# A change to a kernel

A Trainium2 kernel in raw Bass. Each change is traced through the code before it is run; then its result is given, and at the end why.

## The inputs

From the reference program:

~~~python
kernel_name = 'mk_conv_seq_d4_conv_nchw128_r2_a26876'
~~~

The reference program's inputs, by name, type and shape:

~~~text
x: float32 [4, 64, 32, 32]
L0_conv_w1: float32 [64, 64]
L0_conv_b1: float32 [64]
L0_conv_w2: float32 [64, 64]
L0_conv_b2: float32 [64]
L0_conv_w3: float32 [64, 64]
L0_conv_b3: float32 [64]
L0_conv_wd1: float32 [64, 64]
L0_conv_bd1: float32 [64]
L0_conv_wd2: float32 [64, 64]
L0_conv_bd2: float32 [64]
L0_conv_alpha: float32 []
L1_conv_w1: float32 [64, 64, 3, 3]
L1_conv_alpha1: float32 [1]
L1_conv_gamma1: float32 [64]
L1_conv_beta1: float32 [64]
L1_conv_w2: float32 [64, 64, 3, 3]
L1_conv_alpha2: float32 [1]
L1_conv_gamma2: float32 [64]
L1_conv_beta2: float32 [64]
L2_conv_w1: float32 [64, 64, 3, 3]
L2_conv_w2: float32 [64, 64, 3, 3]
L2_conv_gamma1: float32 [64]
L2_conv_beta1: float32 [64]
L2_conv_mean1: float32 [64]
L2_conv_var1: float32 [64]
L2_conv_gamma2: float32 [64]
L2_conv_beta2: float32 [64]
L2_conv_mean2: float32 [64]
L2_conv_var2: float32 [64]
L3_conv_w1: float32 [16, 64]
L3_conv_g1: float32 [16]
L3_conv_b1: float32 [16]
L3_conv_x_min: float32 [16, 4]
L3_conv_x_max: float32 [16, 4]
L3_conv_y_min: float32 [16, 4]
L3_conv_y_max: float32 [16, 4]
L3_conv_g2: float32 [64]
L3_conv_b2: float32 [64]
~~~

## The kernel

This version passes the check below. Parts that the changes do not touch are left out, as marked.

~~~python
from contextlib import ExitStack
import concourse.bass as bass
# ... lines 3 to 8 stand in the diff
NB, C, H, W = 4, 64, 32, 32
S2 = W // 2
# ... lines 11 to 18 stand in the diff
QN, QP = -4.0, 3.0
LEVELS = 15.0
LSQ_G = float((C * C * 9 * QP) ** -0.5)
(P_B1, P_B2, P_B3, P_BD1, P_BD2, P_ALPHA, P_LA, P_L1G, P_L1B, P_L2G, P_L2B, P_L2M, P_L2V, P_G1, P_BT1,
# ... lines 23 to 29 left out
WARM = 10
RELU_DVE = (0, 8)
DIRECT = 3
D_AFTER = 5
# ... lines 34 to 47 stand in the diff
    uses = [("C", 0), ("B", 0)]
    for b in range(NB):
        for t in range(JT):
            uses.append(("S", b * JT + t))
# ... lines 52 to 56 left out
def build(nc, x, wa, wconv, par, cst, out):
# ... lines 58 to 64 left out
    with ExitStack() as ctx:
        def sb(name, shape, dt=F32):
            return ctx.enter_context(nc.sbuf_tensor(name, [128] + shape, dt))
        def sem(name):
            return ctx.enter_context(nc.semaphore(name))
        def sems(name, n):
            return [sem(f"{name}{i}") for i in range(n)]
# ... lines 72 to 81 stand in the diff
        wraw = sb("wraw", [4, NA + NBW])
        wtmp = sb("wtmp", [2, NA + NBW])
        w1f = sb("w1f", [OC])
        w1p = sb("w1p", [3, OC], BF16)
# ... lines 86 to 118 left out
        def sa(name, shape, dt=F32):
            return att.enter_context(nc.sbuf_tensor(name, [128] + shape, dt))
# ... lines 121 to 151 left out
        y2 = sb("y2", [NB, HALF])
        y3 = sb("y3", [NB, HALF])
        tmp = sb("tmp", [2, HALF])
        tmpo = sb("tmpo", [2, HALF])
        x15 = sb("x15", [NB, HALF])
        q_in = sb("q_in", [2, HALF], BF16)
        xi = sb("xi", [NB, HALF], BF16)
        hs = sb("hs", [HALF])
        hblk = sb("hblk", [OC, 128])
        edge_buf = [rows_w[:].rearrange("q o n -> q (o n)")] + [box_t[:, i, :] for i in range(3)]
        xf, fo, ts = (box_t[:, i, :].rearrange("q (o n) -> q o n", o=OC) for i in range(3))
        ps = ctx.enter_context(nc.psum_tensor("ps", [128, 8, 512], F32))
        def slot(u):
# ... lines 165 to 182 stand in the diff
        c_hi, c_top, c_res, c_mid, c_lo = (sem(n) for n in ("c_hi", "c_top", "c_res", "c_mid", "c_lo"))
        par_in, wa_in, cst_in, wconv_in = (sem(n) for n in ("par_in", "wa_in", "cst_in", "wconv_in"))
        w_sum, w_fold, w_parts, biases = (sem(n) for n in ("w_sum", "w_fold", "w_parts", "biases"))
        warm_zero, w_half, first_ready, first_act, bhalf_ready = (sem(n) for n in (
            "warm_zero", "w_half", "first_ready", "first_act", "bhalf_ready"))
        wsrc_in, edge_sum, edge_clip = sem("wsrc_in"), sem("edge_sum"), sem("edge_clip")
        act_step, d_done = sem("act_step"), sem("d_done")
# ... lines 190 to 200 stand in the diff
        ev_var, ev_sqrt, ev_ready = sem("ev_var"), sem("ev_sqrt"), sem("ev_ready")
        bn_mv, bn_avg, bn_var, bn_sqrt, bn_ready = (sems(n, 2) for n in (
            "bn_mv", "bn_avg", "bn_var", "bn_sqrt", "bn_ready"))
        sum_ready = sem("sum_ready")
        q_relu, q_int, q_ready = sem("q_relu"), sem("q_int"), sem("q_ready")
        x15_ready, xi_ready = sem("x15_ready"), sem("xi_ready")
        h_raw, h_mv, h_avg, h_var, h_vavg, h_ve, h_sqrt, h_ab, h_ready = (sem(n) for n in (
            "h_raw", "h_mv", "h_avg", "h_var", "h_vavg", "h_ve", "h_sqrt", "h_ab", "h_ready"))
        tr_ready, hblk_act, hblk_dve = sem("tr_ready"), sem("hblk_act"), sem("hblk_dve")
        t_ready, ts_act, f_ready = sem("t_ready"), sem("ts_act"), sem("f_ready")
        xt_ready, xf_ready = sem("xt_ready"), sem("xf_ready")
        f_stat, f_avg, f_sqr, f_vavg, f_ve, f_sqrt, f_bias, f_scale, f_add, f_out = (sem(n) for n in (
            "f_stat", "f_avg", "f_sqr", "f_vavg", "f_ve", "f_sqrt", "f_bias", "f_scale", "f_add", "f_out"))
# ... lines 214 to 220 stand in the diff
            sp.dma_start(xd[0:64, 0, :], x[:, 0:HW]).then_inc(x_in[0], 16)
            sp.dma_start(xd[64:128, 0, :], x[:, 0:HW]).then_inc(x_in[0], 16)
            sp.dma_start(consts[:], cst).then_inc(cst_in, 16)
# ... lines 224 to 235 left out
        def _(pe):
            mm = nc.tensor.matmul
            pe.wait_ge(warm_zero, 1)
            for _ in range(WARM):
                mm(ps[:, 6, :], warm[:, 0:128], warm, start=True, stop=True)
            def project_first(kind):
                o = slot((kind, 0))
                w0 = 0 if kind == "B" else 128
                for h in range(2):
                    cols = slice(512 * h, 512 * h + 512)
                    mm(o[:, cols], whalf[:, w0:w0 + 128], xd[:, 0, cols], start=True, stop=True)\
                        .then_inc(first_ready, 1)
            def wait_slot(n):
                if n >= 3:
                    if n < 5:
                        pe.wait_ge(first_act, 2 * (n - 2))
                    elif uses[n - 3][0] == "D":
# ... lines 253 to 255 left out
            def project(n, kind, b):
# ... lines 257 to 260 left out
                elif b == 1:
# ... lines 262 to 264 left out
                if kind == "D":
                    if b == 0:
                        pe.wait_ge(w_half, 3)
                    for t in range(JT):
                        cols = slice(128 * t, 128 * t + 128)
                        v = o[:, 64 * t:64 * t + 64]
                        if b < PLAIN:
                            last = mm(v, xd[:, b, cols], whalf[:, 320:384], start=True, stop=True)
                            continue
                        mm(v, x12[:, b - PLAIN, cols], w11[:, 320:384], start=True, stop=False)
                        mm(v, x12[:, b - PLAIN, cols], w22[:, 320:384], start=False, stop=False)
                        last = mm(v, x13[:, b - PLAIN, cols], w31[:, 320:384], start=False, stop=True)
                    last.then_inc(d_ready, 1)
                    return
                w0 = 0 if kind == "B" else 128
                for h in range(2):
                    cols = slice(512 * h, 512 * h + 512)
                    if b < PLAIN:
                        last = mm(o[:, cols], whalf[:, w0:w0 + 128], xd[:, b, cols], start=True, stop=True)
                        continue
                    mm(o[:, cols], w11[:, w0:w0 + 128], x12[:, b - PLAIN, cols], start=True, stop=False)
                    mm(o[:, cols], w22[:, w0:w0 + 128], x12[:, b - PLAIN, cols], start=False, stop=False)
                    last = mm(o[:, cols], w31[:, w0:w0 + 128], x13[:, b - PLAIN, cols], start=False, stop=True)
                last.then_inc(bc_ready, 1)
            def scores(n, g):
# ... lines 290 to 293 left out
                elif g == DIRECT or t == 0:
# ... lines 295 to 297 left out
                if g < DIRECT:
                    for h in range(2):
                        cols = slice(512 * h, 512 * h + 512)
                        last = mm(slot(("S", g))[:, cols], bhalf[:, 128 * g:128 * g + 128], c32[:, cols],
                                  start=True, stop=True)
                    last.then_inc(s_ready, 1)
                    return
                o = slot(("S", g))
                j = slice(128 * t, 128 * t + 128)
                for w, m in ((b11, c12), (b22, c12), (b31, c13)):
                    for h in range(2):
                        last = mm(o[:, 512 * h:512 * h + 512], w[:, b % 2, j], m[:, b % 2, 512 * h:512 * h + 512],
                                  start=w is b11, stop=w is b31)
                last.then_inc(s_ready, 1)
            def values(g):
                b, t = divmod(g, JT)
                y = ps[:, 6 + b % 2, :]
                if t == 0:
# ... lines 316 to 319 left out
                    for n, (w, m) in enumerate(terms):
                        for p in range(2):
                            mm(y[64 * p:64 * p + 64, :], w[:, 256:320], m[:, 512 * p:512 * p + 512],
                               start=n == 0, stop=False)
                pe.wait_ge(dz_ready, g + 1)
                for p in range(2):
                    last = mm(y[64 * p:64 * p + 64, :], dz[:, g % 4, :], probs[:, g % 3, 512 * p:512 * p + 512],
                              start=False, stop=t == JT - 1)
                last.then_inc(pv_done, 1)
# ... lines 329 to 333 left out
            mm(ps[:, 7, 0:64], wsrc[0:64, 0:128], wsp[0:64, 256:320], start=True, stop=True)
            mm(ps[:, 7, 64:128], b3b[0:64, :], wsp[0:64, 256:320], start=True, stop=True).then_inc(w_fold, 1)
            for n, (kind, i) in enumerate(uses):
                if n < 2:
                    continue
                if kind == "S":
                    scores(n, i)
                    if i >= LAG:
# ... lines 342 to 379 stand in the diff
                pe.wait_ge(bn_mv[k], 1)
# ... lines 381 to 409 stand in the diff
                col = xi[:, b, :].rearrange("q (r s) -> q r s", s=S2)[:, :, s]
                pick = ident_bf[:].rearrange("q (p o x) -> q p o x", p=2, x=BOX)
                for x_ in range(BOX):
                    last = mm(ps[32 * x_:32 * x_ + 32, BANKS[1][b], 32 * s:32 * s + 32], col, pick[:, :, :, x_],
                              start=True, stop=True)
                return last
            def bottleneck(b):
                pe.wait_ge(xi_ready, b + 1)
                for i in range(3):
                    last = mm(ps[32 * b:32 * b + 32, H_BANK, :], wp[:, i, :], xi[:, b, :], start=i == 0, stop=i == 2)
                return last
            def residuals(b, h):
                for s in range(8 * h, 8 * h + 8):
# ... lines 423 to 433 stand in the diff
            residuals(1, 0)
            residuals(1, 1)
            pe.wait_ge(h_mv, 1)
            mm(ps[:, AVG_BANK, 0:2], consts[:, K_AVG8:K_AVG8 + 128], hmv[:], start=True, stop=True).then_inc(h_avg, 1)
            keep_busy(3, BANKS[0][3])
            pe.wait_ge(h_var, 1)
            mm(ps[:, HT_BANK, 0:1], consts[:, K_AVG8:K_AVG8 + 128], h_v[:], start=True, stop=True).then_inc(h_vavg, 1)
            residuals(2, 0)
            residuals(2, 1)
            keep_busy(3, BANKS[0][3])
            pe.wait_ge(h_ready, 1)
            for sq in range(4):
                cols = slice(128 * sq, 128 * sq + 128)
                last = mm(ps[:, HT_BANK, cols], hs[:, cols], consts[:, K_ID:K_ID + 128], start=True, stop=True)
            last.then_inc(tr_ready, 1)
            residuals(3, 0)
            residuals(3, 1)
            keep_busy(2, BANKS[0][3])
# ... lines 452 to 455 left out
            def box_rows(g):
                pe.wait_ge(xf_ready, g + 1)
                for o in range(4 * g, 4 * g + 4):
                    last = mm(ps[:, BANKS[1][g], 128 * (o % 4):128 * (o % 4) + 128], hblk[:, o, :], rows_w[:, o, :],
                              start=True, stop=True)
                last.then_inc(t_ready, 1)
            def box_columns(g):
                pe.wait_ge(ts_act, g + 1)
                for o in range(4 * g, 4 * g + 4):
                    for x_ in range(BOX):
                        last = mm(ps[32 * x_:32 * x_ + 32, BANKS[0][g], 128 * (o % 4):128 * (o % 4) + 128],
                                  ts[:, o, 32 * x_:32 * x_ + 32],
                                  cols_blk[:, BOX * o + x_].rearrange("q b j -> q (b j)"), start=True, stop=True)
                last.then_inc(f_ready, 1)
# ... lines 470 to 478 left out
            avg, means, variances = consts[:, K_AVGQ:K_AVGQ + 128], ps[:, BANKS[1][0], 0:OC], ps[:, BANKS[1][1], 0:OC]
            mm(means, avg, st2[:, :, 1], start=True, stop=False)
            mm(means, avg, st2[:, :, 4], start=False, stop=True).then_inc(f_avg, 1)
            mm(variances, avg, st2[:, :, 2], start=True, stop=False)
            mm(variances, avg, st2[:, :, 5], start=False, stop=False)
            pe.wait_ge(f_sqr, 1)
            mm(variances, avg, f_sq[:, :, 0], start=False, stop=False)
            mm(variances, avg, f_sq[:, :, 1], start=False, stop=True).then_inc(f_vavg, 1)
        @block.scalar
        def _(act):
# ... lines 489 to 491 left out
            def run(o, i, f, **kw):
                return nc.scalar.activation(o, i, f, **kw)
            def x_first(b):
                act.wait_ge(x_in[b], 32)
                run(x13[:, b - PLAIN, :], xd[:, b, :], ACT.Copy).then_inc(x_cast, 1)
            def first_out(kind, h):
                cols = slice(512 * h, 512 * h + 512)
                act.wait_ge(first_ready, 1 + h + 2 * (kind == "B"))
                o = slot((kind, 0))[:, cols]
                if kind == "C":
                    act.wait_ge(biases, 2)
                    run(c32[:, cols], o, ACT.Identity, bias=nb2[:], scale=-1.0).then_inc(first_act, 1)
                else:
                    run(b32[:, cols], o, ACT.Identity, bias=parm[:, P_B1:P_B1 + 1]).then_inc(first_act, 1)
            def b_out(b):
                act.wait_ge(b_res, b)
                act.wait_ge(bc_ready, 2 * b - 1)
                run(b32[:], slot(("B", b)), ACT.Identity, bias=parm[:, P_B1:P_B1 + 1]).then_inc(act_step, 1)
                act.wait_ge(act_step, act_after[("B", b)])
                run(b11[:, b % 2, :], b32[:], ACT.Copy).then_inc(b_hi, 1)
            def b_repeat(b):
                run(b31[64:128, b % 2, :], b32[64:128, :], ACT.Copy).then_inc(b_rep, 1)
            def c_out(b):
                act.wait_ge(c_res, b)
                act.wait_ge(bc_ready, 2 * b)
                run(c32[:], slot(("C", b)), ACT.Identity, bias=nb2[:], scale=-1.0).then_inc(act_step, 1)
            def c_repeat(b):
                act.wait_ge(act_step, act_after[("C", b)])
                run(c12[0:64, b % 2, :], c32[0:64, :], ACT.Copy).then_inc(c_top, 1)
            def exponentials(g):
                act.wait_ge(max_ready, g + 1)
                if g >= 3:
                    act.wait_ge(pv_done, g - 2)
# ... lines 525 to 531 stand in the diff
                image_out(0, b, ps[:, 6 + b % 2, :], ACT.Identity, bias=bd[:])
            act.wait_ge(warm_zero, 1)
            run(zsum[:, 0:1], warm[:, 0:1], ACT.Exp)
# ... lines 535 to 540 left out
            run(c12[0:64, 0, :], c32[0:64, :], ACT.Copy).then_inc(c_top, 1)
            run(b11[:, 0, :], b32[:], ACT.Copy).then_inc(b_hi, 1)
            run(b31[64:128, 0, :], b32[64:128, :], ACT.Copy).then_inc(b_rep, 1)
            for kind, i in uses:
# ... lines 545 to 560 left out
                if i == NB * JT - 3:
                    act.wait_ge(wconv_in, 16)
                    run(wraw[:, 2:4, 0:512], wraw[:, 2:4, 0:512], ACT.Tanh).then_inc(tanh_done, 1)
            block0_out(NB - 1)
            act.wait_ge(ev_var, 1)
            run(ev_rstd[:], ev_var_r[:], ACT.Sqrt).then_inc(ev_sqrt, 1)
            act.wait_ge(bn_var[0], 1)
            run(bn_rstd[:, 0:1], bn_recip[:, 0:1], ACT.Sqrt).then_inc(bn_sqrt[0], 1)
            act.wait_ge(bn_ready[0], 2)
            for b in range(NB):
                image_out(1, b, ps[:, BANKS[0][b], :], ACT.Relu, bias=bn_b[:, 0:1], scale=bn_a[:, 0:1])
            act.wait_ge(cols_ready, 1)
            for b in range(NB):
                run(cols_blk[:, :, b, :], box_t[:, 2, :].rearrange("q (k j) -> q k j", j=W), ACT.Copy,
                    scale=consts[:, K_MASK + b:K_MASK + b + 1]).then_inc(cols_placed, 1)
            act.wait_ge(bn_var[1], 1)
            run(bn_rstd[:, 1:2], bn_recip[:, 1:2], ACT.Sqrt).then_inc(bn_sqrt[1], 1)
            act.wait_ge(bn_ready[1], 2)
            act.wait_ge(ev_ready, 1)
            def inner(b):
                act.wait_ge(conv_done[2], b + 1)
# ... lines 582 to 602 stand in the diff
                    .then_inc(x15_ready, 1)
            outer_out(0)
            outer_out(1)
            outer_out(2)
            scaled(0)
            inner(0)
# ... lines 609 to 618 stand in the diff
                act.wait_ge(xt_ready, 2 * (b + 1))
                run(xf[:, :, 32 * b:32 * b + 32], ps[:, BANKS[1][b], :].rearrange("q (j o) -> q o j", o=OC), ACT.Copy,
                    scale=1.0 / LEVELS).then_inc(xf_ready, 1)
            def rows_out(g):
                act.wait_ge(t_ready, g + 1)
                run(ts[:, 4 * g:4 * g + 4, :].rearrange("q o n -> q (o n)"), ps[:, BANKS[1][g], :], ACT.Copy)\
# ... lines 625 to 628 left out
            run(h_rstd[:], h_recip[:], ACT.Sqrt).then_inc(h_sqrt, 1)
            act.wait_ge(h_ab, 2)
            run(hs[:].rearrange("q (s r) -> q r s", r=H), ps[:, H_BANK, :].rearrange("q (r s) -> q r s", s=S2),
                ACT.Relu, bias=h_b[:], scale=h_a[:]).then_inc(h_ready, 1)
            x_out(2)
            act.wait_ge(hblk_zero, 1)
            act.wait_ge(tr_ready, 1)
            for q in range(2):
                rows = slice(32 * q, 32 * q + 32)
                run(hblk[rows, :, rows], ps[rows, HT_BANK, :].rearrange("q (m o) -> q o m", o=OC), ACT.Copy)\
# ... lines 639 to 643 left out
            run(f_rstd[:], f_recip[:], ACT.Sqrt).then_inc(f_sqrt, 1)
            act.wait_ge(f_bias, 1)
            for o in range(OC):
                if o not in RELU_DVE:
                    act.wait_ge(f_add, o + 1)
                    run(fo[:, o, :], fo[:, o, :], ACT.Relu, bias=f_b[:, o:o + 1]).then_inc(f_out, 1)
        @block.vector
        def _(dve):
            V = nc.vector
            links = [0]
            def link(ins):
                links[0] += 1
# ... lines 656 to 670 stand in the diff
            V.tensor_scalar(nb2[:], parm[:, P_B2:P_B2 + 1], -1.0, None, ALU.mult).then_inc(biases, 1)
            V.tensor_tensor(bd[:], parm[:, P_BD1:P_BD1 + 1], parm[:, P_BD2:P_BD2 + 1], ALU.add).then_inc(biases, 1)
            V.tensor_copy(b3b, parm[:, P_B3:P_B3 + 1].to_broadcast([128, 128])).then_inc(w_sum, 1)
# ... lines 674 to 683 left out
            def weight_parts():
                dve.wait_ge(w_fold, 1)
                alpha = parm[:, P_ALPHA:P_ALPHA + 1]
                link(V.tensor_scalar(wsp[:, 320:384], ps[:, 7, 0:64], alpha, None, ALU.mult))
                link(V.tensor_scalar(brow[:], ps[:, 7, 64:128], alpha, None, ALU.mult))
# ... lines 689 to 691 left out
                link(V.tensor_tensor(wr[:], wsp[:], w11[:], ALU.subtract))
                V.tensor_copy(w22[:], wr[:]).then_inc(w_parts, 1)
                dve.wait_ge(w_parts, 2)
                V.tensor_tensor(w31[0:64, :], wr[0:64, :], w22[0:64, :], ALU.subtract).then_inc(w_parts, 1)
# ... lines 696 to 714 left out
            def normalise(g):
# ... lines 716 to 719 left out
                if t == 0:
                    dve.wait_ge(d_done, b + 1)
                if g >= 4:
# ... lines 723 to 755 stand in the diff
                link(V.tensor_tensor(lsq[:], la, lsq_t[:], ALU.subtract))
                link(V.tensor_tensor(lsq[:], lsq_t[:], lsq[:], ALU.add))
                link(V.reciprocal(lsq_r[:], lsq[:]))
# ... lines 759 to 762 left out
            def lsq_round(k):
                dve.wait_ge(wconv_in, 16)
                dve.wait_ge(wq_zero, 1)
                w = wtmp[:, k, :]
                link(V.tensor_scalar(w, wraw[:, k, :], lsq_r[:, k:k + 1], QP, ALU.mult, ALU.min))
                link(V.tensor_scalar(w, w, QN, MAGIC, ALU.max, ALU.add))
                V.tensor_scalar(wq[:, k, 0:3, :], w[:, 0:NA].rearrange("q (a n) -> q a n", n=128), MAGIC, None,
                                ALU.subtract).then_inc(wq_ready[k], 3)
# ... lines 771 to 777 stand in the diff
                    .then_inc(wmax_part, 1)
            def tanh_scale():
                dve.wait_ge(wmax_done, 1)
                link(V.tensor_scalar(wden[:], wmax_all[:], 2.0, None, ALU.mult))
                link(V.reciprocal(wden[:], wden[:]))
            def tanh_weights(k):
                n = NA + 128
                w = wtmp[:, k - 2, 0:n]
                dve.wait_ge(wq_ready[k - 2], 5)
                link(V.tensor_scalar(w, wraw[:, k, 0:n], wden[:, k - 2:k - 1], 0.5, ALU.mult, ALU.add))
                link(V.tensor_scalar(w, w, LEVELS, MAGIC, ALU.mult, ALU.add))
                V.tensor_scalar(wq[:, k, 0:3, :], w[:, 0:NA].rearrange("q (a n) -> q a n", n=128), MAGIC,
                                LEVELS / 2, ALU.subtract, ALU.subtract).then_inc(wq_ready[k], 3)
# ... lines 791 to 800 stand in the diff
                V.tensor_scalar(v, v, 0.0, 1.0, ALU.max, ALU.min).then_inc(edge_clip, 1)
            def half_of_b():
                dve.wait_ge(first_act, 3)
# ... lines 804 to 807 left out
            for kind, i in uses:
# ... lines 809 to 828 left out
                if b + 2 < NB:
                    if t == (5 if b == 0 else 0):
                        x_top_copy(b + 2)
# ... lines 832 to 843 stand in the diff
                    lsq_round(0)
                if i == 16:
                    lsq_side(0)
                if i == 25:
                    lsq_round(1)
                if i == 26:
                    lsq_side(1)
# ... lines 851 to 861 stand in the diff
                c = slice(k, k + 1)
                avg = ps[:, BANKS[1 - k][0], 0:2]
                V.bn_aggr(mv[:, k, :], st[:, k].rearrange("q b n -> q (b n)")).then_inc(bn_mv[k], 1)
                dve.wait_ge(bn_avg[k], 1)
                dve.wait_ge(bn_mv[k], 1)
                link(V.tensor_tensor(bn_dev[:, c], mv[:, k, 0:1], avg[:, 0:1], ALU.subtract))
# ... lines 868 to 876 left out
            def inner_normalisation():
# ... lines 878 to 881 left out
                link(V.tensor_tensor(ev_add[:], eb, ev_shift[:], ALU.subtract))
                link(V.tensor_scalar(ev_bias[:], ev_add[:], LEVELS, None, ALU.mult))
                link(V.tensor_scalar(ev_scale[:, 0:1], ev_gain[:, 0:1], 2.0, None, ALU.mult))
                V.tensor_scalar(ev_scale[:, 1:2], ev_gain[:, 1:2], 2.0 / LEVELS, None, ALU.mult).then_inc(ev_ready, 1)
                dve.wait_ge(ev_ready, 1)
            def link_stats(k, b):
                dve.wait_ge(conv_done[k], b + 1)
                link(V.bn_stats(st[:, k, b, :], ps[:, BANKS[k][b], :]))
            for b in range(NB - 1):
                link_stats(0, b)
            inner_normalisation()
# ... lines 893 to 911 stand in the diff
                    dve.wait_ge(gen[2], b - 1)
                V.scalar_tensor_tensor(tmp[:, b % 2, :], ps[:, BANKS[1][b], :], bn_a[:, 1:2], y1[:, b, :],
                                       ALU.mult, ALU.add).then_inc(sum_ready, 1)
            def round_inner(b):
                v = tmp[:, b % 2, :]
# ... lines 917 to 927 stand in the diff
                dve.wait_ge(x15_ready, b + 1)
                link(V.scalar_tensor_tensor(v, ps[:, BANKS[1][b], :], ev_scale[:, 1:2], x15[:, b, :],
# ... lines 930 to 947 stand in the diff
            outer(1)
            round_inner(3)
            outer(2)
            outer(3)
            dve.wait_ge(h_raw, 1)
            link(V.bn_stats(hst[:], ps[:, H_BANK, :]))
# ... lines 954 to 956 left out
            link(V.tensor_tensor(h_dev[:], hmv[:, 0:1], ps[:, AVG_BANK, 0:1], ALU.subtract))
            V.scalar_tensor_tensor(h_v[:], h_dev[:], h_dev[:], hmv[:, 1:2], ALU.mult, ALU.add).then_inc(h_var, 1)
            link(V.tensor_scalar(h_gain[:], parm[:, P_G1:P_G1 + 1], 1.0 / LEVELS, None, ALU.mult))
            link(V.scalar_tensor_tensor(h_mg[:], ps[:, AVG_BANK, 0:1], -1.0, h_gain[:], ALU.mult, ALU.mult))
            dve.wait_ge(h_vavg, 1)
            link(V.tensor_scalar(h_ve_t[:], ps[:, HT_BANK, 0:1], LEVELS ** -2, EPS, ALU.mult, ALU.add))
# ... lines 963 to 967 left out
            dve.wait_ge(hblk_zero, 1)
            dve.wait_ge(tr_ready, 1)
            for q in range(2, 4):
                rows = slice(32 * q, 32 * q + 32)
                V.tensor_copy(hblk[rows, :, rows], ps[rows, HT_BANK, :].rearrange("q (m o) -> q o m", o=OC))\
                    .then_inc(hblk_dve, 1)
            for o in range(OC):
                if o % 4 == 0:
                    dve.wait_ge(f_ready, o // 4 + 1)
                last = V.bn_stats(st2[:, o, :], ps[:, BANKS[0][o // 4], 128 * (o % 4):128 * (o % 4) + 128])
            last.then_inc(f_stat, 1)
            dve.wait_ge(f_avg, 1)
            dve.wait_ge(f_stat, 1)
            link(V.tensor_copy(f_mean[:], ps[:, BANKS[1][0], 0:OC]))
            link(V.tensor_tensor(f_dev[:], st2[:, :, 1:5:3], f_mean[:].unsqueeze(2).to_broadcast([128, OC, 2]),
                                 ALU.subtract))
# ... lines 984 to 986 left out
            link(V.tensor_scalar(f_v[:], ps[:, BANKS[1][1], 0:OC], 1.0 / 64, EPS, ALU.mult, ALU.add))
# ... lines 988 to 993 left out
            for o in range(OC):
                V.scalar_tensor_tensor(fo[:, o, :], ps[:, BANKS[0][o // 4], 128 * (o % 4):128 * (o % 4) + 128],
# ... lines 996 to 1004 left out
        def _(pool):
            G = nc.gpsimd
            links = [0]
            def link(ins):
# ... lines 1009 to 1015 stand in the diff
            pool.wait_ge(id_ready, 1)
            def x_residual(b):
                pool.wait_ge(x_cast, b - PLAIN + 1)
                G.tensor_tensor(rx[64:128, :], xd[64:128, b, :], x13[64:128, b - PLAIN, :], ALU.subtract)\
                    .then_inc(x_res, 1)
                pool.wait_ge(x_res, b - PLAIN + 1)
            def x_third(b):
                pool.wait_ge(x_mid, b - PLAIN + 1)
                G.tensor_tensor(x13[64:128, b - PLAIN, :], rx[64:128, :], x12[64:128, b - PLAIN, :], ALU.subtract)\
                    .then_inc(x_parts, 1)
                pool.wait_ge(x_parts, b - PLAIN + 1)
            def b_residual(b):
                pool.wait_ge(b_hi, b + 1)
                G.tensor_tensor(rb[:], b32[:], b11[:, b % 2, :], ALU.subtract).then_inc(b_res, 1)
                pool.wait_ge(b_res, b + 1)
            def b_third(b):
                pool.wait_ge(b_mid, b + 1)
                G.tensor_tensor(b31[0:64, b % 2, :], rb[0:64, :], b22[0:64, b % 2, :], ALU.subtract)\
                    .then_inc(b_lo, 1)
                pool.wait_ge(b_lo, b + 1)
            def c_residual(b):
                pool.wait_ge(c_hi, b + 1)
                G.tensor_tensor(rc[64:128, :], c32[64:128, :], c13[64:128, b % 2, :], ALU.subtract)\
                    .then_inc(c_res, 1)
                pool.wait_ge(c_res, b + 1)
            def c_third(b):
                pool.wait_ge(c_mid, b + 1)
# ... lines 1043 to 1058 stand in the diff
                                consts[:, table:table + W].unsqueeze(1).to_broadcast([128, C, W]), ALU.add)\
                    .then_inc(edge_sum, 1)
                pool.wait_ge(edge_sum, i + 1)
# ... lines 1062 to 1067 left out
            link(G.memset(wp[:], 0.0))
            link(G.tensor_copy(w1p[:, 0, :], w1))
            link(G.tensor_tensor(w1f[:], w1, w1p[:, 0, :], ALU.subtract))
            link(G.tensor_copy(w1p[:, 1, :], w1f[:]))
            link(G.tensor_tensor(w1p[:, 2, :], w1f[:], w1p[:, 1, :], ALU.subtract))
            link(G.tensor_copy(wp[0:64, :, 0:OC], w1p[0:64]))
            G.tensor_copy(wp[64:128, :, OC:2 * OC], w1p[64:128]).then_inc(wp_ready, 1)
# ... lines 1075 to 1080 left out
            x_third(2)
            x_residual(3)
            b_residual(2)
            x_third(3)
# ... lines 1085 to 1102 stand in the diff
            pool.wait_ge(edge_clip, 2)
            G.tensor_tensor(edge_buf[0], edge_buf[0], edge_buf[1], ALU.subtract).then_inc(rows_ready, 1)
            pool.wait_ge(rows_ready, 1)
            pool.wait_ge(edge_clip, 4)
            G.tensor_tensor(edge_buf[3], edge_buf[2], edge_buf[3], ALU.subtract).then_inc(cols_ready, 1)
            pool.wait_ge(cols_ready, 1)
# ... lines 1109 to 1117 stand in the diff
    q = np.arange(128)
    k[:, K_ID:K_ID + 128] = np.eye(128)
    k[:, K_AVG2:K_AVG2 + 128] = (q[:, None] % 64 == q[None] % 64) / 2
    k[:, K_AVG8:K_AVG8 + 128] = (q[:, None] % 16 == q[None] % 16) / 8
# ... lines 1122 to 1131 left out
def kernel(**inputs):
# ... lines 1133 to 1136 left out
    x = a["x"].reshape(NB, C, H, S2, 2).transpose(1, 0, 4, 2, 3).reshape(C, NB * HW)
# ... lines 1138 to 1142 left out
    def taps(w, picks):
        t = w.transpose(1, 2, 3, 0)
        return np.concatenate([np.concatenate([t[:, kh, kw, :] for kh, kw in picks[p]], axis=1) for p in range(2)])
    col = {(0, 0): 1, (1, 0): 2, (0, 1): 0, (1, 1): 1}
    main = [[(kh, col[i, o]) for kh in range(3) for o in range(2)] for i in range(2)]
    side1 = [[(kh, 2) for kh in range(3)], [(kh, 0) for kh in range(3)]]
    side2 = [[(0, 2), (1, 2), (2, 2)], [(1, 0), (2, 0), (0, 0)]]
    wconv = np.concatenate([taps(a[n], [m + s for m, s in zip(main, side)]) for n, side in (
# ... lines 1151 to 1172 left out
    got = r.results[0]["out"].reshape(BOX, H, OC, NB, W)
    return np.ascontiguousarray(got.transpose(3, 2, 0, 1, 4)).reshape(NB, C, H, W)
~~~

## The check

Each version is built for the chip and then run in the instruction-level simulator with its race detector on. The run must end, and the outputs must be finite and agree with the reference within bounds. A version can fail by a data race, a semaphore race, a deadlock, NaN or inf, wrong values, a read of memory that it has not written, or a refusal by the build. The simulator fills memory that was never written with NaN and refuses most reads of bytes that still belong to an earlier tile.

## Change 1, to the kernel above

~~~diff
--- before.py
+++ after.py
@@ -3,6 +3,7 @@
 from concourse import mybir
 F32 = mybir.dt.float32
 BF16 = mybir.dt.bfloat16
+F32R = mybir.dt.float32r
 ALU = mybir.AluOpType
 ACT = mybir.ActivationFunctionType
 AX = mybir.AxisListType
@@ -11,8 +12,8 @@
 HW = H * W
 HALF = H * S2
 JT = HW // 128
-RP = H + 2
-PAD = RP * S2
+PITCH = S2 + 1
+PAD = 1 + (H + 2) * PITCH + 1
 OC, BOX = 16, 4
 EPS = 1e-5
 MAGIC = 12582912.0
@@ -34,14 +35,9 @@
 PLAIN = 2
 H_BANK, HT_BANK, AVG_BANK = 6, 4, 5
 BANKS = ((6, 4, 5, 0), (7, 1, 2, 3))
-ORDER_1 = ((0, 0), (1, 0), (0, 1), (1, 1), (0, 2), (2, 0), (2, 1), (1, 2), (3, 0), (3, 1), (2, 2), (3, 2))
-ORDER_2 = ((2, 0, 0), (2, 0, 1), (2, 1, 0), (2, 0, 2), (2, 1, 1), (2, 2, 0), (2, 2, 1), (2, 1, 2), (2, 3, 0),
-           (3, 0, 0), (2, 2, 2), (2, 3, 1), (3, 1, 0), (2, 3, 2))
 LAG = 2
 def c_after(b):
     return DIRECT if b == 0 else 2
-def gpsimd_sides(k, b):
-    return (k == 0 and b < NB - 1) or (k == 2 and b < 2)
 def b_after(b):
     return 1 if b == 0 else 0
 def attention_uses():
@@ -72,10 +68,9 @@
         parm = sb("parm", [P_COLS])
         consts = sb("consts", [K_COLS])
         ident_bf = sb("ident_bf", [128], BF16)
-        wq = sb("wq", [4, 6, 128], BF16)
-        parts = sb("parts", [3, NB, 2, PAD], BF16)
-        wside = sb("wside", [3, 3, 2, 64], BF16)
-        res = sb("res", [2, HALF])
+        wq = sb("wq", [4, 6, 128], F32R)
+        img = sb("img", [2, NB, PAD], F32R)
+        spin = sb("spin", [512], BF16)
         y1 = sb("y1", [NB, HALF])
         box_t = sb("box_t", [3, C * H])
         rows_w = sb("rows_w", [OC, BOX * H])
@@ -165,18 +160,11 @@
             n = slot_of[u]
             return ps[:, 2 * n:2 * n + 2, :].rearrange("q a n -> q (a n)")
         y_of = (y1, y2, y3)
-        def main(i, b):
-            return parts[:, i, b, 0, S2:S2 + HALF]
-        def side(i, b, half, skew):
-            place = 2 if i == 2 else half
-            q = slice(64 * half, 64 * half + 64)
-            to_q = slice(64 * (1 - half), 64 * (1 - half) + 64) if i == 1 else q
-            first = 0 if (skew and half) else S2
-            o = parts[to_q, place, b, 1, first:first + HALF].rearrange("q (r s) -> q r s", s=S2)
-            to, of = (slice(1, S2), slice(0, S2 - 1)) if half else (slice(0, S2 - 1), slice(1, S2))
-            def moved(t):
-                return t[q].rearrange("q (r s) -> q r s", s=S2)[:, :, of]
-            return o[:, :, to], moved
+        def image(part, b, kh=1, ds=0, q=slice(0, 128)):
+            first = 1 + PITCH * kh + ds
+            return img[q, part, b, first:first + H * PITCH].rearrange("q (r s) -> q r s", s=PITCH)[:, :, 0:S2]
+        def as_rows(t):
+            return t.rearrange("q (r s) -> q r s", s=S2)
         x_in = sems("x_in", NB)
         x_cast, x_top, x_res, x_mid, x_parts = (sem(n) for n in ("x_cast", "x_top", "x_res", "x_mid", "x_parts"))
         b_hi, b_res, b_mid, b_lo, b_rep = (sem(n) for n in ("b_hi", "b_res", "b_mid", "b_lo", "b_rep"))
@@ -190,11 +178,10 @@
         bc_ready, d_ready, s_ready = sem("bc_ready"), sem("d_ready"), sem("s_ready")
         max_ready, rz_ready, dz_ready, pv_done = sem("max_ready"), sem("rz_ready"), sem("dz_ready"), sem("pv_done")
         gen = sems("gen", 3)
-        main_done, side_done, r_done = sems("main_done", 3), sems("side_done", 3), sem("r_done")
+        hi_done, lo_done, sides_done = sem("hi_done"), sem("lo_done"), sem("sides_done")
         conv_done = sems("conv_done", 4)
         wq_ready = sems("wq_ready", 4)
-        wq_zero, borders_zero, skew_zero, hblk_zero = (sem(n) for n in (
-            "wq_zero", "borders_zero", "skew_zero", "hblk_zero"))
+        wq_zero, borders_zero, hblk_zero = (sem(n) for n in ("wq_zero", "borders_zero", "hblk_zero"))
         tanh_done, wmax_part, wmax_done = sem("tanh_done"), sem("wmax_part"), sem("wmax_done")
         rows_ready, cols_ready, cols_placed = sem("rows_ready"), sem("cols_ready"), sem("cols_placed")
         wp_ready, id_ready = sem("wp_ready"), sem("id_ready")
@@ -214,7 +201,7 @@
         chain = sem("dve_chain")
         pchain = sem("pool_chain")
         stored, f_out_dve = sem("stored"), sem("f_out_dve")
-        warm = main(0, 0)
+        warm = spin[:]
         block = ctx.enter_context(nc.Block())
         @block.sync
         def _(sp):
@@ -342,38 +329,45 @@
                         values(i - LAG)
                 else:
                     project(n, kind, i)
-            def convolve(k, b, i):
-                bank = ps[:, BANKS[k % 2][b], :]
-                nbw = 3 if k < 2 else 2
-                last_part = 2 if k < 3 else 0
-                n = NB * k + b
+            def main_taps(k, b, part):
                 if k == 3:
-                    pe.wait_ge(q_ready, 3 * (b + 1))
+                    pe.wait_ge(q_ready, b + 1)
                 else:
-                    pe.wait_ge(main_done[i], n + 1)
+                    pe.wait_ge((hi_done, lo_done)[part], NB * k + b + 1)
                 for kh in range(3):
-                    mm(bank, wq[:, k, kh, :], parts[:, i, b, 0, S2 * kh:S2 * kh + HALF],
-                       start=i == 0 and kh == 0, stop=False)
-                if i == 1:
-                    pe.wait_ge(side_done[0], 2 * (n + 1))
-                    pe.wait_ge(side_done[1], 2 * (n + 1))
-                    for kh in range(nbw):
-                        for half in range(2):
-                            o = slice(64 * (1 - half), 64 * (1 - half) + 64)
-                            mm(bank[o], wside[:, k, kh, half, :], parts[:, half, b, 1, S2 * kh:S2 * kh + HALF],
-                               start=False, stop=False)
-                elif i == last_part:
-                    if k < 3:
-                        pe.wait_ge(side_done[2], 2 * (n + 1))
-                    for kh in range(nbw):
-                        last = mm(bank, wq[:, k, 3 + kh, :], parts[:, 2, b, 1, S2 * kh:S2 * kh + HALF],
-                                  start=False, stop=kh == nbw - 1)
-                if i == last_part:
-                    last.then_inc(conv_done[k], 1)
+                    mm(ps[:, BANKS[k % 2][b], :], wq[:, k, kh, :], image(part, b, kh),
+                       start=part == 0 and kh == 0, stop=False)
+            def side_taps(k, even, odd, stop=False):
+                n, down = (3, 0) if k < 2 else (2, 1)
+                last = (1 if k < 3 else 0, n - 1)
+                for part in range(last[0] + 1):
+                    for a in range(n):
+                        end = stop and (part, a) == last
+                        o = mm(ps[:, BANKS[k % 2][odd], :], wq[64:128, k, 3 + a, :],
+                               image(part, odd, a + down, -1, slice(64, 128)), start=False, stop=end)
+                        e = mm(ps[:, BANKS[k % 2][even], :], wq[0:64, k, 3 + a, :],
+                               image(part, even, a, 1, slice(0, 64)), start=False, stop=end)
+                done = conv_done[k] if stop else sides_done
+                o.then_inc(done, 1)
+                e.then_inc(done, 1)
+            swaps = [0]
+            def swap_images():
+                swaps[0] += 2
+                pe.wait_ge(sides_done, swaps[0])
+            def convolve(k, b):
+                main_taps(k, b, 0)
+                main_taps(k, b, 1)
+            def convolve_rest(k):
+                swap_images()
+                side_taps(k, 1, 0, stop=True)
+                convolve(k, 2)
+                convolve(k, 3)
+                side_taps(k, 2, 3)
+                swap_images()
+                side_taps(k, 3, 2, stop=True)
             def keep_busy(n, bank):
                 for _ in range(n):
-                    mm(ps[:, bank, :], ident_bf[:], wq[:, 0, 0:4, :].rearrange("q a n -> q (a n)"),
-                       start=True, stop=True)
+                    mm(ps[:, bank, :], ident_bf[:], spin[:], start=True, stop=True)
             def average(k):
                 spare = BANKS[1 - k][3]
                 keep_busy(4, spare)
@@ -381,29 +375,36 @@
                 mm(ps[:, BANKS[1 - k][0], 0:2], consts[:, K_AVG2:K_AVG2 + 128], mv[:, k, :],
                    start=True, stop=True).then_inc(bn_avg[k], 1)
                 keep_busy((9, 15)[k], spare)
-            pe.wait_ge(wq_ready[0], 9)
-            pe.wait_ge(borders_zero, 1)
+            pe.wait_ge(wq_ready[0], 5)
+            pe.wait_ge(borders_zero, 3)
             pe.wait_ge(id_ready, 1)
             pe.wait_ge(gen[0], NB - 1)
-            convolve(0, 0, 0)
-            convolve(0, 0, 1)
+            main_taps(0, 0, 0)
             values(NB * JT - 2)
-            convolve(0, 0, 2)
+            main_taps(0, 0, 1)
             values(NB * JT - 1)
             pe.wait_ge(act_step, act_after[("S", NB * JT - 1)])
-            for b in range(1, NB):
-                for i in range(3):
-                    convolve(0, b, i)
+            convolve(0, 1)
+            side_taps(0, 0, 1)
+            convolve_rest(0)
             average(0)
-            pe.wait_ge(wq_ready[1], 9)
-            for b, i in ORDER_1:
-                convolve(1, b, i)
+            pe.wait_ge(wq_ready[1], 5)
+            convolve(1, 0)
+            convolve(1, 1)
+            side_taps(1, 0, 1)
+            convolve_rest(1)
             average(1)
-            pe.wait_ge(wq_ready[2], 11)
+            pe.wait_ge(wq_ready[2], 7)
+            convolve(2, 0)
+            convolve(2, 1)
+            side_taps(2, 0, 1)
+            convolve_rest(2)
             pe.wait_ge(wq_ready[3], 7)
-            pe.wait_ge(skew_zero, 2)
-            for k, b, i in ORDER_2:
-                convolve(k, b, i)
+            main_taps(3, 0, 0)
+            main_taps(3, 1, 0)
+            side_taps(3, 0, 1)
+            swap_images()
+            side_taps(3, 1, 0, stop=True)
             pe.wait_ge(wp_ready, 1)
             pe.wait_ge(id_ready, 1)
             def residual(b, s):
@@ -423,11 +424,14 @@
                     last = residual(b, s)
                 last.then_inc(xt_ready, 1)
             bottleneck(0)
-            convolve(3, 2, 0)
+            main_taps(3, 2, 0)
             residuals(0, 0)
-            convolve(3, 3, 0)
+            main_taps(3, 3, 0)
+            side_taps(3, 2, 3)
             residuals(0, 1)
             bottleneck(1)
+            swap_images()
+            side_taps(3, 3, 2, stop=True)
             bottleneck(2)
             keep_busy(5, BANKS[0][3])
             bottleneck(3).then_inc(h_raw, 1)
@@ -525,7 +529,7 @@
                 run(probs[:, g % 3, :], slot(("S", g)), ACT.Exp, bias=nmax[:, g:g + 1], scale=-1.0,
                     accum_out=zsum[:, g:g + 1]).then_inc(act_step, 1)
             def image_out(k, b, src, func, **kw):
-                run(main(0, b), src, func, **kw).then_inc(main_done[0], 1)
+                run(image(0, b), as_rows(src), func, **kw).then_inc(hi_done, 1)
                 run(y_of[k][:, b, :], src, func, **kw).then_inc(gen[k], 1)
             def block0_out(b):
                 act.wait_ge(pv_done, JT * (b + 1))
@@ -582,21 +586,12 @@
                 if b < 2:
                     act.wait_ge(gen[2], b + 3)
                 else:
-                    act.wait_ge(q_ready, 3 * (b - 1))
+                    act.wait_ge(q_ready, b - 1)
                 run(tmp[:, b % 2, :], ps[:, BANKS[0][b], :], ACT.Relu, bias=ev_bias[:, 0:1], scale=ev_scale[:, 0:1])\
                     .then_inc(q_relu, 1)
             def outer_out(b):
                 act.wait_ge(sum_ready, b + 1)
                 image_out(2, b, tmp[:, b % 2, :], ACT.Relu, bias=bn_b[:, 1:2])
-                act.wait_ge(main_done[0], 2 * NB + b + 1)
-                for half in range(2):
-                    o, moved = side(0, b, half, True)
-                    run(o, moved(main(0, b)), ACT.Copy).then_inc(side_done[0], 1)
-            def third_sides(b):
-                act.wait_ge(main_done[2], 2 * NB + b + 1)
-                for half in range(2):
-                    o, moved = side(2, b, half, True)
-                    run(o, moved(main(2, b)), ACT.Copy).then_inc(side_done[2], 1)
             def scaled(b):
                 act.wait_ge(gen[2], b + 1)
                 run(x15[:, b, :], y3[:, b, :], ACT.Identity, bias=ev_bias[:, 1:2], scale=LEVELS)\
@@ -609,10 +604,8 @@
             outer_out(3)
             scaled(1)
             scaled(2)
-            third_sides(2)
             inner(1)
             scaled(3)
-            third_sides(3)
             inner(2)
             inner(3)
             def x_out(b):
@@ -656,15 +649,11 @@
                 ins.then_inc(chain, 1)
                 dve.wait_ge(chain, links[0])
             V.memset(warm, 0.0).then_inc(warm_zero, 1)
-            images = parts[:].rearrange("q i b a n -> q (i b a) n")
-            shadows = parts[:, :, :, 1, :].rearrange("q i b (r s) -> q i b r s", s=S2)
-            dve.wait_ge(warm_zero, 1)
-            link(V.memset(images[:, :, 0:S2], 0.0))
-            link(V.memset(images[:, :, PAD - S2:PAD], 0.0))
-            link(V.memset(shadows[:, 0, :, :, S2 - 1], 0.0))
-            link(V.memset(shadows[:, 1, :, :, 0], 0.0))
-            link(V.memset(shadows[0:64, 2, :, :, S2 - 1], 0.0))
-            V.memset(shadows[64:128, 2, :, :, 0], 0.0).then_inc(borders_zero, 1)
+            images = img[:].rearrange("q i b n -> q (i b) n").bitcast(F32)
+            V.memset(images[:, :, 0:1 + PITCH], 0.0).then_inc(borders_zero, 1)
+            V.memset(images[:, :, PAD - 1 - PITCH:PAD], 0.0).then_inc(borders_zero, 1)
+            V.memset(images[:, :, 2 * PITCH:2 * PITCH + H * PITCH].rearrange("q i (r s) -> q i r s", s=PITCH)[:, :, :, 0], 0.0)\
+                .then_inc(borders_zero, 1)
             dve.wait_ge(wa_in, 16)
             V.tensor_scalar(whalf[:, 0:256], wsp[:, 0:256], 0.5, None, ALU.mult).then_inc(w_half, 1)
             dve.wait_ge(par_in, 16)
@@ -723,33 +712,16 @@
                     dve.wait_ge(pv_done, g - 3)
                 V.tensor_scalar(dz[:, g % 4, :], d32[:, b % 2, t, :], rz[:, g:g + 1], None, ALU.mult)\
                     .then_inc(dz_ready, 1)
-            def side_copies(k, b, i):
-                dve.wait_ge(main_done[i], NB * k + b + 1)
-                for half in range(2):
-                    o, moved = side(i, b, half, k == 2)
-                    V.tensor_copy(o, moved(main(i, b))).then_inc(side_done[i], 1)
-            def split_residual(k, b):
-                n = NB * k + b
-                dve.wait_ge(main_done[0], n + 1)
+            def low_part(k, b):
+                dve.wait_ge(hi_done, NB * k + b + 1)
                 dve.wait_ge(gen[k], b + 1)
-                if n >= 2:
-                    dve.wait_ge(side_done[2], 2 * (n - 1))
-                V.tensor_tensor(res[:, b % 2, :], y_of[k][:, b, :], main(0, b), ALU.subtract).then_inc(r_done, 1)
-            def split_second(k, b):
-                dve.wait_ge(r_done, NB * k + b + 1)
-                V.tensor_copy(main(1, b), res[:, b % 2, :]).then_inc(main_done[1], 1)
-                side_copies(k, b, 1)
+                V.tensor_tensor(image(1, b), as_rows(y_of[k][:, b, :]), image(0, b).bitcast(F32), ALU.subtract)\
+                    .then_inc(lo_done, 1)
             def place_b(k, src, nbw):
                 for half in range(2):
                     q = slice(64 * half, 64 * half + 64)
                     o = slice(64 * (1 - half), 64 * (1 - half) + 64)
                     yield wq[q, k, 3:3 + nbw, o], src[q, NA:NA + 64 * nbw].rearrange("q (a n) -> q a n", n=64)
-            def side_weights(k):
-                dve.wait_ge(wq_ready[k], 5)
-                for half in range(2):
-                    q, o = slice(64 * half, 64 * half + 64), slice(64 * (1 - half), 64 * (1 - half) + 64)
-                    for to in (q, o):
-                        V.tensor_copy(wside[to, k, :, half, :], wq[q, k, 3:6, o]).then_inc(wq_ready[k], 1)
             def lsq_scales():
                 la = parm[:, P_LA:P_LA + 2]
                 link(V.tensor_scalar(lsq_t[:], la, LSQ_G, None, ALU.mult))
@@ -771,7 +743,6 @@
             def lsq_side(k):
                 for o, i in place_b(k, wtmp[:, k, :], 3):
                     V.tensor_scalar(o, i, MAGIC, None, ALU.subtract).then_inc(wq_ready[k], 1)
-                side_weights(k)
             def tanh_max():
                 dve.wait_ge(tanh_done, 1)
                 V.tensor_reduce(wmax[:], wraw[:, 2:4, 0:NA], AX.X, ALU.max, apply_absolute_value=True)\
@@ -791,10 +762,8 @@
                 for o, i in place_b(k, w, 2):
                     V.tensor_scalar(o, i, MAGIC, LEVELS / 2, ALU.subtract, ALU.subtract).then_inc(wq_ready[k], 1)
                 dve.wait_ge(wq_ready[k], 5)
-                V.memset(wq[0:64, k, 0, 64:128], 0.0).then_inc(wq_ready[k], 1)
-                V.memset(wq[64:128, k, 2, 0:64], 0.0).then_inc(wq_ready[k], 1)
-                if k == 2:
-                    side_weights(k)
+                V.memset(wq[0:64, k, 0, 64:128].bitcast(F32), 0.0).then_inc(wq_ready[k], 1)
+                V.memset(wq[64:128, k, 2, 0:64].bitcast(F32), 0.0).then_inc(wq_ready[k], 1)
             def clip_edges(i):
                 v = edge_buf[i]
                 dve.wait_ge(edge_sum, i + 1)
@@ -832,12 +801,8 @@
                     elif t == (6 if b == 0 else 1):
                         x_middle(b + 2)
                 if b >= 1:
-                    if t == 5:
-                        side_copies(0, b - 1, 0)
-                    elif t == 6:
-                        split_residual(0, b - 1)
-                    elif t == 7:
-                        split_second(0, b - 1)
+                    if t == 6:
+                        low_part(0, b - 1)
                 if i == 8:
                     lsq_scales()
                 if i == 16:
@@ -851,11 +816,8 @@
                 if i >= NB * JT - 4:
                     clip_edges(i - (NB * JT - 4))
             normalise(NB * JT - 1)
-            side_copies(0, NB - 1, 0)
-            split_residual(0, NB - 1)
-            split_second(0, NB - 1)
+            low_part(0, NB - 1)
             tanh_max()
-            side_copies(0, NB - 1, 2)
             tanh_scale()
             tanh_weights(2)
             def normalisation(k):
@@ -893,19 +855,12 @@
             link_stats(0, 3)
             normalisation(0)
             for b in range(NB):
-                side_copies(1, b, 0)
-                split_residual(1, b)
-                split_second(1, b)
-                if b:
-                    side_copies(1, b - 1, 2)
-            side_copies(1, NB - 1, 2)
+                low_part(1, b)
             tanh_weights(3)
             link_stats(1, 0)
             link_stats(1, 1)
             link_stats(1, 2)
             link_stats(1, 3)
-            V.memset(shadows[:, 1, :, RP - 2, :], 0.0).then_inc(skew_zero, 1)
-            V.memset(shadows[64:128, 2, :, RP - 2, :], 0.0).then_inc(skew_zero, 1)
             normalisation(1)
             def add_residual(b):
                 if b >= 2:
@@ -917,11 +872,7 @@
                 dve.wait_ge(q_relu, b + 1)
                 V.tensor_scalar(q_in[:, b % 2, :], v, MAGIC, MAGIC, ALU.add, ALU.subtract).then_inc(q_int, 1)
                 dve.wait_ge(q_int, b + 1)
-                v = q_in[:, b % 2, :]
-                V.tensor_scalar(main(0, b), v, LEVELS, None, ALU.min).then_inc(q_ready, 1)
-                for half in range(2):
-                    o, moved = side(2, b, half, True)
-                    V.tensor_scalar(o, moved(v), LEVELS, None, ALU.min).then_inc(q_ready, 1)
+                V.tensor_scalar(image(0, b), as_rows(q_in[:, b % 2, :]), LEVELS, None, ALU.min).then_inc(q_ready, 1)
             def outer(b):
                 v = tmpo[:, b % 2, :]
                 dve.wait_ge(conv_done[3], b + 1)
@@ -930,18 +881,15 @@
                                             ALU.mult, ALU.add))
                 link(V.tensor_scalar(xi[:, b, :], v, MAGIC, MAGIC, ALU.add, ALU.subtract))
                 V.tensor_scalar(xi[:, b, :], xi[:, b, :], 0.0, LEVELS, ALU.max, ALU.min).then_inc(xi_ready, 1)
-            def split_two(b):
-                split_residual(2, b)
-                split_second(2, b)
             add_residual(0)
             add_residual(1)
-            split_two(0)
+            low_part(2, 0)
             add_residual(2)
-            split_two(1)
+            low_part(2, 1)
             add_residual(3)
-            split_two(2)
+            low_part(2, 2)
             round_inner(0)
-            split_two(3)
+            low_part(2, 3)
             round_inner(1)
             outer(0)
             round_inner(2)
@@ -1009,7 +957,7 @@
                 links[0] += 1
                 ins.then_inc(pchain, 1)
                 pool.wait_ge(pchain, links[0])
-            G.memset(wq[:], 0.0).then_inc(wq_zero, 1)
+            G.memset(wq[:].bitcast(F32), 0.0).then_inc(wq_zero, 1)
             pool.wait_ge(wq_zero, 1)
             pool.wait_ge(cst_in, 16)
             G.tensor_copy(ident_bf[:], consts[:, K_ID:K_ID + 128]).then_inc(id_ready, 1)
@@ -1043,16 +991,6 @@
                 G.tensor_tensor(c13[64:128, b % 2, :], rc[64:128, :], c12[64:128, b % 2, :], ALU.subtract)\
                     .then_inc(c_lo, 1)
                 pool.wait_ge(c_lo, b + 1)
-            def third_part(k, b):
-                n = NB * k + b
-                pool.wait_ge(main_done[1], n + 1)
-                G.tensor_tensor(main(2, b), res[:, b % 2, :], main(1, b), ALU.subtract).then_inc(main_done[2], 1)
-                pool.wait_ge(main_done[2], n + 1)
-                for half in range(2 if gpsimd_sides(k, b) else 0):
-                    o, moved = side(2, b, half, k == 2)
-                    G.tensor_tensor(o, moved(res[:, b % 2, :]), moved(main(1, b)), ALU.subtract)\
-                        .then_inc(side_done[2], 1)
-                    pool.wait_ge(side_done[2], 2 * n + 1 + half)
             def edge(i, offset, table):
                 G.tensor_tensor(edge_buf[i].rearrange("q (k j) -> q k j", j=W),
                                 parm[:, offset:offset + C].unsqueeze(2).to_broadcast([128, C, W]),
@@ -1085,18 +1023,14 @@
             b_third(2)
             c_residual(2)
             c_third(2)
-            third_part(0, 0)
             b_residual(3)
             b_third(3)
             c_residual(3)
             c_third(3)
-            third_part(0, 1)
             edge(0, P_XMAX, K_IR1)
             edge(1, P_XMIN, K_IR)
             edge(2, P_YMAX, K_JW1)
             edge(3, P_YMIN, K_JW)
-            third_part(0, 2)
-            third_part(0, 3)
             pool.wait_ge(wmax_part, 1)
             G.partition_all_reduce(wmax_all[:], wmax[:], 128, bass.bass_isa.ReduceOp.max).then_inc(wmax_done, 1)
             pool.wait_ge(wmax_done, 1)
@@ -1109,9 +1043,6 @@
             pool.wait_ge(pv_done, NB * JT)
             G.memset(hblk[:], 0.0).then_inc(hblk_zero, 1)
             pool.wait_ge(hblk_zero, 1)
-            for k in (1, 2):
-                for b in range(NB):
-                    third_part(k, b)
 def constants():
     import numpy as np
     k = np.zeros((128, K_COLS), np.float32)
~~~

### Trace

1. Hunks in order.
- `F32R` named; `PITCH = 17`, `PAD = 1 + 34*17 + 1 = 580`; `RP`, `ORDER_1`, `ORDER_2`, `gpsimd_sides` removed.
- `wq` becomes float32r; `parts`, `wside`, `res` replaced by `img [2, 4, 580]` float32r and `spin [512]` bf16.
- `image()` and `as_rows()` replace `main` and `side`.
- Semaphores `hi_done`, `lo_done`, `sides_done` replace `main_done`, `side_done`, `r_done`, `skew_zero`.
- `warm = spin[:]`.
- PE: `main_taps`, `side_taps`, `swap_images`, `convolve_rest`; new waits on `wq_ready`, `borders_zero`; banks `BANKS[0] = 6,4,5,0`, `BANKS[1] = 7,1,2,3`.
- ACT: `image_out` writes `image(0, b)`; `q_ready` counts by 1; side copies gone.
- DVE: three border memsets; `low_part`; `side_weights` gone; bitcast memsets; `round_inner` writes one image.
- Pool: bitcast memset of `wq`; `third_part` gone.

2. Space. Old: `parts` 3·4·2·544·2 = 26,112 B, `wq` 6,144, `wside` 2,304, `res` 4,096; total 38,656 B. New: `img` 18,560, `wq` 12,288, `spin` 1,024; total 31,872 B. The kernel shrinks.

3. Indexing. `image(part, b)` starts at 18; data row r holds 18+17r to 33+17r, the gap is 34+17r. Memsets cover 0:18, 562:580, and 34+17r for r = 0..31 (34 to 561). With the data this covers all 580 elements. Reads: kh=2, ds=0 slices 35:579; a=2, ds=+1 slices 36:580 and reads up to 578; a=0, ds=−1 slices from 0. With ds=−1 column 0 reads the previous gap, with ds=+1 column 15 reads the own gap, both zero. For k≥2, `a + down` is 1 or 2, matching `side2` picks (1,0),(2,0) for the upper half and (0,2),(1,2) for the lower. No unwritten byte is read and no slice leaves the tensor.

4. Counts. `borders_zero`: three increments, wait 3. `wq_ready[0]`, `[1]`: 3 + 1 + 1 = 5, wait 5. `wq_ready[2]`, `[3]`: 3 + 2 + 2 = 7, wait 7. `hi_done`, `lo_done`: 12 increments each, one engine each, wait `NB*k + b + 1` runs 1..12. `q_ready`: 4 increments; `inner(2)` waits 1, `inner(3)` waits 2. `sides_done`: two first passes per k, 2 each, 16 in all; `swaps` runs 2, 4, … 16. These agree.

5. Which banks do the two row tiles of `side_taps` write? `o` uses rows 64:128, `e` rows 0:64. `side_taps(0, 0, 1)`: `o` to bank 4, `e` to bank 6. After the swap: `o` to bank 6, `e` to bank 4. The Trainium skill, PSUM — Partial Sum Buffer, states that different row tiles may not write one bank at once and that software must synchronise them. `swap_images()` waits `sides_done >= 2`, met only after both last matmuls complete, and the same page says matmuls complete in program order. The neighbours `main_taps` and `keep_busy` use all 128 rows; `residuals(0, 0)` and `bottleneck(0)` write banks 7 and 6 while k=3 pair (2,3) writes 2 and 3. `values(31)` goes to bank 7. The swap line closes this.

6. Accumulation. Each bank gets `start=True` once at `part == 0 and kh == 0`; `stop` falls on the last matmul of the second pass for both banks. No `start=True` matmul enters an open bank: `keep_busy` in `average(k)` uses `BANKS[1-k][3]`, the other set.

7. Does `conv_done[k] >= b + 1` mean image b is finished? `convolve_rest` calls `side_taps(k, 1, 0, stop=True)`, so `odd = 0`, `even = 1`. `o` writes image 0's bank and increments first; `e` writes image 1's bank. `side_taps(k, 3, 2, stop=True)`: `o` is image 2, `e` image 3. Counts 1, 2, 3, 4 map to images 0, 1, 2, 3. `link_stats(0, 0)` reads bank 6 while `e` still writes bank 4, a different bank. The order holds.

8. Rewrites of `img` against PE reads. k=1 `image_out` follows `bn_ready[0]`, which follows `link_stats(0, 3)` and `conv_done[0] >= 4`. k=2 `outer_out` follows `sum_ready`, after `link_stats(1, 3)`. `round_inner(b)` writes `image(0, b)` after `q_relu >= b + 1`, which `inner(b)` raises after `conv_done[2] >= b + 1`. For b=0 the count 1 comes from the last `o`; earlier matmuls are complete, and the trailing `e` reads image 1, not image 0. `low_part(2, b)` read `image(0, b)` earlier, and the chain `lo_done` → PE → `conv_done[2]` → `q_relu` orders it. First writes by `block0_out` touch no border byte.

9. Could the new order deadlock? PE finishes all of k=2 before k=3. It needs `hi_done` 12 and `lo_done` 12. ACT order: `outer_out(0..2)`, `scaled(0)`, `inner(0)`, `outer_out(3)`. `inner(0)` waits `conv_done[2] >= 1`, which needs images 0 and 1 only: `lo_done` 10 from `low_part(2, 1)`, after `hi_done` 10 from `outer_out(1)`. It also waits `gen[2] >= 3`, its own `outer_out(2)`. DVE: `add_residual(3)` waits `gen[2] >= 2`; `low_part(2, 2)` waits `hi_done` 11; `round_inner(0)` waits `q_relu` 1; `low_part(2, 3)` waits `hi_done` 12 from `outer_out(3)`. PE then completes k=2. `round_inner(1)` needs `inner(1)`, available; `outer(0)` waits `conv_done[3] >= 1`, needing `q_ready` 2, already issued. PE's `bottleneck(0)` gets `xi_ready` 1; `main_taps(3, 2, 0)` gets `q_ready` 3 from `round_inner(2)`; `main_taps(3, 3, 0)` needs `round_inner(3)`, after `outer(1)`, which needs `conv_done[3] >= 2`. `outer(2)` needs the last swap pass, reached after `bottleneck(1)`. No cycle forms.

10. k=3 writes banks 7, 1, 2, 3, read by `add_residual`. `q_ready` 1 comes after `add_residual(3)` through `sum_ready`, `outer_out` and the in-order DVE increments. `tmp` reuse: `inner(0)` overwrites slot 0 after `gen[2] >= 3`, and `inner(1)` slot 1 after `gen[2] >= 4`. Closed by those waits.

11. Removed waits. `side_weights` waited `wq_ready[k] >= 5`; `tanh_weights` still waits `wq_ready[k - 2] >= 5` before reusing `wtmp`. `third_part` ordered only `res` and `parts`. `spin` is written once, and PE and ACT wait `warm_zero`.

12. Operand legality. ACT and DVE write float32r SBUF; all addresses are 4-byte aligned. Matmuls pair float32r with float32r, moving 32×16 = 512 columns into one bank, M=128, output from partition 0. `lhsT` and `rhs` start on the same partition, 0 or 64, as the Trainium skill, TensorE: Matmul & The Clock Gate, requires. `low_part` has both SBUF inputs from partition 0. On builder rules for float32r producers, for the F32-bitcast memsets, or for row tiling in this dtype, the Trainium skill does not say.

13. Values. hi + lo = y for any rounding of hi, since `low_part` subtracts the stored bits. Weights are integers −4..3 or half-integers up to 7.5, and k=3 inputs are integers up to 15. Side weights sit at `wq[q, k, 3+a, o]` with zeros elsewhere from the Pool memset. Each image receives one lower-half and one upper-half pass.

14. No printed line yields a race, hang or wrong index. The open risk is a build check on float32r. The riskiest new access is the two row tiles meeting in one bank, closed by `pe.wait_ge(sides_done, swaps[0])`. The version is expected to pass.

Verdict before the run: it passes the check (chance of passing: 62 in 100).

### Result

The version passed the check.

## Why change 1 passed

A near version failed with a data race:

~~~text
PsumBankConflict: PSUM bank conflict (core 0): PE WRITE(ps) and the earlier PE WRITE(ps) both use PSUM bank 6, partitions 0-31, and nothing orders them: the earlier instruction is PE instruction #382 and engine PE is only synchronized with PE instructions through #362. PSUM collision: two Tensor Engine matmuls from different row tiles (stationary operands at SBUF partitions 0 and 64, tiling mode 64x128) write the same PSUM bank quadrant (partitions 0-127 and 0-127) without ordering. The PE array runs different row tiles of one tiling mode concurrently; on trn2 this is NRT error 1004 (PSUM_COLLISION) at 4 or more fp32 columns per matmul and silently wrong sums at 1-2 columns.
[cut]
~~~

From that version to this one (the hunks that bear on the fault; one other is left out):

~~~diff
--- before.py
+++ after.py
@@ -36,5 +36,4 @@
 H_BANK, HT_BANK, AVG_BANK = 6, 4, 5
 BANKS = ((6, 4, 5, 0), (7, 1, 2, 3))
-PAIRS = ((0, 1), (2, 3))
 LAG = 2
 def c_after(b):
@@ -180,5 +179,5 @@
         max_ready, rz_ready, dz_ready, pv_done = sem("max_ready"), sem("rz_ready"), sem("dz_ready"), sem("pv_done")
         gen = sems("gen", 3)
-        hi_done, lo_done = sem("hi_done"), sem("lo_done")
+        hi_done, lo_done, sides_done = sem("hi_done"), sem("lo_done"), sem("sides_done")
         conv_done = sems("conv_done", 4)
         wq_ready = sems("wq_ready", 4)
@@ -339,22 +338,32 @@
                     mm(ps[:, BANKS[k % 2][b], :], wq[:, k, kh, :], image(part, b, kh),
                        start=part == 0 and kh == 0, stop=False)
-            def side_taps(k, pair, part):
-                n, down, last = (3, 0, part == 1) if k < 2 else (2, 1, part == 1 or k == 3)
-                for a in range(n):
-                    for even, odd in (pair, pair[::-1]):
-                        stop = last and a == n - 1 and odd == pair[0]
+            def side_taps(k, even, odd, stop=False):
+                n, down = (3, 0) if k < 2 else (2, 1)
+                last = (1 if k < 3 else 0, n - 1)
+                for part in range(last[0] + 1):
+                    for a in range(n):
+                        end = stop and (part, a) == last
                         o = mm(ps[:, BANKS[k % 2][odd], :], wq[64:128, k, 3 + a, :],
-                               image(part, odd, a + down, -1, slice(64, 128)), start=False, stop=stop)
+                               image(part, odd, a + down, -1, slice(64, 128)), start=False, stop=end)
                         e = mm(ps[:, BANKS[k % 2][even], :], wq[0:64, k, 3 + a, :],
-                               image(part, even, a, 1, slice(0, 64)), start=False, stop=stop)
-                if last:
-                    o.then_inc(conv_done[k], 1)
-                    e.then_inc(conv_done[k], 1)
-            def convolve(k, pair):
-                for part in range(2):
-                    for b in pair:
-                        main_taps(k, b, part)
-                for part in range(2):
-                    side_taps(k, pair, part)
+                               image(part, even, a, 1, slice(0, 64)), start=False, stop=end)
+                done = conv_done[k] if stop else sides_done
+                o.then_inc(done, 1)
+                e.then_inc(done, 1)
+            swaps = [0]
+            def swap_images():
+                swaps[0] += 2
+                pe.wait_ge(sides_done, swaps[0])
+            def convolve(k, b):
+                main_taps(k, b, 0)
+                main_taps(k, b, 1)
+            def convolve_rest(k):
+                swap_images()
+                side_taps(k, 1, 0, stop=True)
+                convolve(k, 2)
+                convolve(k, 3)
+                side_taps(k, 2, 3)
+                swap_images()
+                side_taps(k, 3, 2, stop=True)
             def keep_busy(n, bank):
                 for _ in range(n):
@@ -376,26 +385,25 @@
             values(NB * JT - 1)
             pe.wait_ge(act_step, act_after[("S", NB * JT - 1)])
-            main_taps(0, 1, 0)
-            main_taps(0, 1, 1)
-            side_taps(0, PAIRS[0], 0)
-            side_taps(0, PAIRS[0], 1)
-            main_taps(0, 2, 0)
-            main_taps(0, 2, 1)
-            main_taps(0, 3, 0)
-            main_taps(0, 3, 1)
-            side_taps(0, PAIRS[1], 0)
-            side_taps(0, PAIRS[1], 1)
+            convolve(0, 1)
+            side_taps(0, 0, 1)
+            convolve_rest(0)
             average(0)
             pe.wait_ge(wq_ready[1], 5)
-            convolve(1, PAIRS[0])
-            convolve(1, PAIRS[1])
+            convolve(1, 0)
+            convolve(1, 1)
+            side_taps(1, 0, 1)
+            convolve_rest(1)
             average(1)
             pe.wait_ge(wq_ready[2], 7)
-            convolve(2, PAIRS[0])
-            convolve(2, PAIRS[1])
+            convolve(2, 0)
+            convolve(2, 1)
+            side_taps(2, 0, 1)
+            convolve_rest(2)
             pe.wait_ge(wq_ready[3], 7)
             main_taps(3, 0, 0)
             main_taps(3, 1, 0)
-            side_taps(3, PAIRS[0], 0)
+            side_taps(3, 0, 1)
+            swap_images()
+            side_taps(3, 1, 0, stop=True)
             pe.wait_ge(wp_ready, 1)
             pe.wait_ge(id_ready, 1)
~~~

The change adds row tiling. In `side_taps`, `o` loads `wq[64:128, ...]` and `e` loads `wq[0:64, ...]`, and each image's bank needs one pass from each half. The deciding rule is in the Trainium skill, PSUM — Partial Sum Buffer: different row tiles may not write one bank at once, and software must order them. The message agrees.

The near version swapped inside the tap loop: `for even, odd in (pair, pair[::-1])`. For k=0 and pair (0, 1), `e` writes bank 6 from partition 0, and the next matmul, `o`, writes bank 6 from partition 64 with no wait between them. That is likely the pair in the message: bank 6, stationary operands at partitions 0 and 64, earlier instruction #382.

Here each call keeps one row tile per bank: `side_taps(0, 0, 1)` sends `o` to bank 4 and `e` to bank 6. Its last `o` and `e` each increment `sides_done`, and `pe.wait_ge(sides_done, swaps[0])` holds the swapped pass until both have completed. The same skill page says matmuls complete in program order, so the earlier taps are done too. Eight first passes give 16 increments against waits 2 to 16. The kernel before the change fed its side matmuls all 128 partitions, so it had no such pair. Chip: not run.

The trace in hindsight. Step 5 decided it: it named the row-tile hazard and `swap_images()`.

Step 10 is loose: it says `q_ready` 1 comes after `add_residual(3)` "through `sum_ready`, `outer_out` and the in-order DVE increments". Only the last of these reaches `add_residual(3)`, which stands before `round_inner(0)` in the DVE stream; `inner(0)` follows only `outer_out(2)`, which is `sum_ready` 3. An order by semaphore waits comes from `main_taps(2, 3, 1)` waiting for `lo_done` 12, behind `hi_done` 12 and `sum_ready` 4.

Step 13's "hi + lo = y for any rounding" was a guess: `image(1, b)` is float32r too.

The result settles step 12's doubt: the build accepts the float32r writes, the bitcast memsets and the row tiling. Values agree in the simulator only.

To carry over. When a change splits matmuls into row tiles (stationary operand at partition 0 or 64) that accumulate into one PSUM bank, list the bank and row tile of each consecutive matmul. Every switch of row tile within one tiling mode on a bank quadrant needs a PE wait from which the earlier matmul's completion follows, or an explicit drain.
